# A change to a kernel

A Trainium2 kernel in Tile for eight cores. Each change is traced through the code before it is run; then its result is given, and at the end why.

## The inputs

From the reference program:

~~~python
kernel_name = 'mk_conv_preact_d2_conv_nchw256_d268d0'
~~~

The reference program's inputs, by name, type and shape, before any split over the cores:

~~~text
x: bfloat16 [32, 256, 32, 32]
L0_conv_weight: bfloat16 [256, 256, 3, 3]
L0_conv_bias: bfloat16 [256]
L1_conv_w1: bfloat16 [64, 256]
L1_conv_bn_gamma: bfloat16 [64]
L1_conv_bn_beta: bfloat16 [64]
L1_conv_bn_mean: bfloat16 [64]
L1_conv_bn_var: bfloat16 [64]
L1_conv_w2: bfloat16 [784, 64]
L1_conv_b2: bfloat16 [784]
~~~

## The kernel

This version passes the check below.

~~~python
import numpy as np
import concourse.bass as bass
from concourse import mybir
from concourse import replica_groups as RG
from concourse.dve_ops import TENSOR_ADD_SAT
from concourse.libnrt import PhysicalAddress
BF = mybir.dt.bfloat16
F16 = mybir.dt.float16
F32 = mybir.dt.float32
AF = mybir.ActivationFunctionType
ALU = mybir.AluOpType
NI = 4
HW = 1024
RB, CB = 11, 4
NW = RB * CB
PS = 24
Q = 126
FMAX = 65504.0
def input_shard_spec():
    return {"x": (("core_a", "core_b", "hbm"), None, None, None)}
def weave(*streams):
    steps = [(p, n, g) for n, (g, ps) in enumerate(st for st in streams if st) for p in ps]
    for _, _, g in sorted(steps, key=lambda e: (e[0], e[1])):
        next(g, None)
def kernel(tc, ins, outs):
    nc = tc.nc
    out = outs[0]
    x = ins["x"]
    gmat = np.zeros((128, 128), np.float32)
    for c in range(128):
        gmat[c, (c // 8) * 8:(c // 8) * 8 + 8] = 1.0 / 8.0
    par = (np.arange(128) // 16) % 2
    const = np.concatenate([gmat, (par == 0)[:, None], (par == 1)[:, None], np.eye(128)], axis=1).astype(np.float32)
    const_d = nc.inline_tensor(const)
    with tc.tile_pool(name="land", bufs=1, space=bass.MemoryType.DRAM) as dpool, \
            tc.sbuf_pool(name="persist", bufs=1) as pp, \
            tc.sbuf_pool(name="work", bufs=2) as wk, \
            tc.psum_pool(name="ps_cv", bufs=2) as ps_cv, \
            tc.psum_pool(name="ps_gen", bufs=4) as ps_gen, \
            tc.psum_pool(name="ps_c", bufs=1) as ps_c:
        land = [dpool.tile([8, 256, HW], BF, name=f"land{i}") for i in range(NI)]
        xt = [pp.tile([128, 2, HW], BF, name=f"x{i}") for i in range(NI)]
        with tc.collective(replica_groups=[list(range(8))], shared_outs=[l[:] for l in land], sems=2 * NI + 2) as cc:
            def xload(i):
                nc.scalar.dma_start(out=xt[i][:], in_=x[i].rearrange("(h c) y w -> c h (y w)", h=2))
            cst = pp.tile([128, 258], F32, name="cst")
            wpool_cm = tc.sbuf_pool(name="wload", bufs=1)
            wpool = wpool_cm.__enter__()
            wraw = [wpool.tile([128, 2304], BF, name=f"wraw{i}") for i in range(2)]
            wq = [wpool.tile([128, 2304], F16, name=f"wq{i}") for i in range(2)]
            wv = ins["L0_conv_weight"]
            for h in range(2):
                nc.sync.dma_start(out=xt[0][:, h, :], in_=x[0, 128 * h:128 * h + 128].rearrange("c y w -> c (y w)"))
            nc.scalar.dma_start(out=cst[:], in_=const_d[:])
            for oh in range(2):
                nc.sync.dma_start(out=wraw[oh][:], in_=wv[oh * 128:(oh + 1) * 128].rearrange("o c i j -> o (c i j)"))
            w1raw = pp.tile([128, 256], BF, name="w1raw")
            w2raw = pp.tile([98, 8, 128], BF, name="w2raw")
            b2raw = pp.tile([16, 49], BF, name="b2raw")
            cbb = pp.tile([128, 2], BF, name="cbb")
            bnb = pp.tile([128, 4], BF, name="bnb")
            ae = [pp.tile([128, 2, 34, 2, 17], F16, name=f"ae{i}") for i in range(2)]
            V = [pp.tile([128, 2, 4, 34, 16], F16, name=f"V{i}") for i in range(2)]
            zpad = [pp.tile([128, 2, CB, 39, 14], BF, name=f"zpad{i}") for i in range(2)]
            yt = [pp.tile([128, CB, 33, 8], BF, name=f"yt{i}") for i in range(2)]
            wp = pp.tile([128, 16, 168], BF, name="wp")
            bp = pp.tile([16, 168], BF, name="bp")
            xw = [pp.tile([128, 3, 4, CB, 128], BF, name=f"xw{k}") for k in range(2)]
            with nc.allow_non_contiguous_dma(reason="small parameter loads"):
                nc.sync.dma_start(out=cbb[:], in_=ins["L0_conv_bias"].rearrange("(h c) -> c h", h=2))
                for d in range(2):
                    nc.sync.dma_start(out=w2raw[:, :, 64 * d:64 * d + 64],
                                      in_=ins["L1_conv_w2"].rearrange("(t r) o -> r t o", r=98))
                    nc.sync.dma_start(out=w1raw[64 * d:64 * d + 64, :], in_=ins["L1_conv_w1"][:, :])
                for d in range(2):
                    for n, nm in enumerate(("bn_gamma", "bn_beta", "bn_mean", "bn_var")):
                        nc.sync.dma_start(out=bnb[64 * d:64 * d + 64, n:n + 1],
                                          in_=ins["L1_conv_" + nm].rearrange("(c o) -> c o", o=1))
                nc.sync.dma_start(out=b2raw[:], in_=ins["L1_conv_b2"].rearrange("(g k) -> g k", g=16))
            for k in range(2):
                for r in (0, 33):
                    nc.gpsimd.memset(ae[k][:, :, r], 0.0)
                nc.gpsimd.memset(ae[k][:, :, 1:33, 1, 0:1], 0.0)
                nc.gpsimd.memset(ae[k][:, :, 1:33, 0, 0:1], 0.0)
                nc.gpsimd.memset(ae[k][:, :, 1:33, :, 16:17], 0.0)
            nc.gpsimd.memset(wp[:], 0.0)
            nc.gpsimd.memset(bp[:], 0.0)
            for k in range(2):
                for h in range(2):
                    nc.gpsimd.memset(zpad[k][:, h, :, 0:3], 0.0)
                    nc.gpsimd.memset(zpad[k][:, h, :, 35:39], 0.0)
                    nc.gpsimd.memset(zpad[k][:, h, 0, 3:35, 0:3], 0.0)
                    nc.gpsimd.memset(zpad[k][:, h, 3, 3:35, 11:14], 0.0)
                nc.gpsimd.memset(yt[k][:, :, 32, :], 0.0)
                nc.gpsimd.memset(xw[k][64:128, 1, 3], 0.0)
            gm = cst[:, 0:128]
            m0, m1 = cst[:, 128:129], cst[:, 129:130]
            idf = cst[:, 130:258]
            warmw = pp.tile([128, 512], BF, name="warmw")
            nc.vector.memset(warmw[:], 0.0)
            eps = pp.tile([128, 2], F32, name="eps")
            nc.vector.memset(eps[:, 0:1], 1e-5)
            nc.vector.memset(eps[:, 1:2], 0.25e-5)
            warm = pp.tile([128, 1], F32, name="warm")
            nc.scalar.activation(warm[:], eps[:, 0:1], AF.Sqrt)
            ident = pp.tile([128, 128], BF, name="ident")
            nc.vector.tensor_copy(ident[:], idf)
            idq = {}
            for v in (0.5, 0.25, -0.25):
                idq[v] = pp.tile([128, 128], F16, name=f"idq{len(idq)}")
                nc.vector.tensor_scalar(idq[v][:], idf, v, None, ALU.mult)
            cbias = pp.tile([128, 2], F32, name="cbias")
            def stats(src, tag, var_scale, eps_col, sc):
                st = wk.tile([128, 2, 2, 6], F32, name="st" + tag)
                mv = wk.tile([128, 2, 2], F32, name="mv" + tag)
                for h in range(2):
                    for k in range(2):
                        nc.vector.bn_stats(st[:, h, k, :], src[:, h, 512 * k:512 * k + 512])
                    yield
                for h in range(2):
                    nc.vector.bn_aggr(mv[:, h, :], st[:, h, :, :])
                sq = wk.tile([128, 2], F32, name="sq" + tag)
                nc.vector.tensor_tensor(sq[:], mv[:, :, 0], mv[:, :, 0], ALU.mult)
                nc.vector.tensor_tensor(mv[:, :, 1], mv[:, :, 1], sq[:], ALU.add)
                yield
                ps = ps_gen.tile([128, 512], F32, name="gen")
                nc.tensor.matmul(ps[:, 0:4], gm, mv[:].rearrange("p h s -> p (h s)"), start=True, stop=True)
                yield
                gv = wk.tile([128, 2, 2], F32, name="gv" + tag)
                nc.vector.tensor_copy(gv[:].rearrange("p h s -> p (h s)"), ps[:, 0:4])
                nc.vector.tensor_tensor(sq[:], gv[:, :, 0], gv[:, :, 0], ALU.mult)
                nc.vector.tensor_tensor(sq[:], gv[:, :, 1], sq[:], ALU.subtract)
                nc.vector.tensor_scalar(sq[:], sq[:], 0.0, None, ALU.max)
                nc.scalar.activation(sq[:], sq[:], AF.Sqrt, bias=eps[:, eps_col:eps_col + 1], scale=var_scale)
                yield
                nc.vector.reciprocal(sc[:, :, 0], sq[:])
                nc.vector.scalar_tensor_tensor(sc[:, :, 1], gv[:, :, 0], -1.0, sc[:, :, 0], ALU.mult, ALU.mult)
                yield
            U = [pp.tile([128, 24, 128], F16, name=f"U{oh}") for oh in range(2)]
            TAPS = (((0, 0.5),), ((0, 0.25), (1, 0.25), (2, 0.25)), ((0, 0.25), (1, -0.25), (2, 0.25)), ((2, 0.5),))
            combos = [(k, ch, i) for k in range(4) for ch in range(2) for i in range(3)]
            def clip_steps(oh):
                for q in range(2):
                    sl = slice(1152 * q, 1152 * q + 1152)
                    nc.vector.tensor_scalar(wq[oh][:, sl], wraw[oh][:, sl], FMAX, -FMAX, ALU.min, ALU.max)
            def prep_conv_w(oh):
                wvw = wq[oh][:].rearrange("o (c t) -> o c t", t=9)
                for n0 in range(0, 24, 4):
                    ps = ps_gen.tile([128, 4, 128], F32, name="gen")
                    for u in range(4):
                        k, ch, i = combos[n0 + u]
                        for m, (j, v) in enumerate(TAPS[k]):
                            nc.tensor.matmul(ps[:, u, :], wvw[:, ch * 128:ch * 128 + 128, 3 * i + j], idq[v][:],
                                             start=(m == 0), stop=(m == len(TAPS[k]) - 1))
                    if (n0 // 4) % 2:
                        nc.vector.tensor_copy(U[oh][:, n0:n0 + 4, :], ps[:])
                    else:
                        nc.scalar.copy(U[oh][:, n0:n0 + 4, :], ps[:])
                    yield
            w1T = pp.tile([128, 2, 128], BF, name="w1T")
            bnsc = pp.tile([128, 2], F32, name="bnsc")
            ab = pp.tile([Q, 16, PS], BF, name="ab")
            def prep_involution():
                ps = ps_gen.tile([128, 4, 256], BF, name="gen")
                for h in range(2):
                    nc.tensor.transpose(ps[:, 0, h * 128:h * 128 + 128], w1raw[:, h * 128:h * 128 + 128], ident[:])
                nc.vector.tensor_copy(w1T[:].rearrange("p h o -> p (h o)"), ps[:, 0, :])
                yield
                ps = ps_gen.tile([128, 1024], BF, name="gen")
                for t in range(8):
                    nc.tensor.transpose(ps[:, 98 * t:98 * t + 98], w2raw[:, t, :], ident[0:98, 0:98])
                nc.vector.tensor_copy(wp[:].rearrange("p g (a b) -> p g a b", b=14)[:, :, 2:9, 7:14],
                                      ps[:, 0:784].rearrange("p (g i j) -> p g i j", g=16, i=7))
                nc.vector.tensor_copy(bp[:].rearrange("p (a b) -> p a b", b=14)[:, 2:9, 7:14],
                                      b2raw[:].rearrange("g (i j) -> g i j", i=7))
                yield
                ps = ps_gen.tile([128, 512], F32, name="gen")
                for r in range(3):
                    for s in range(8):
                        off = 14 * (2 - r) + 7 - s
                        nc.tensor.matmul(ps[0:Q, (r * 8 + s) * 16:(r * 8 + s) * 16 + 16],
                                         bp[:, off:off + Q], ident[0:16, 0:16], start=True, stop=True)
                nc.vector.tensor_copy(ab[:].rearrange("p g s -> p s g"), ps[0:Q, 0:384].rearrange("p (s g) -> p s g", g=16))
                bnf = pp.tile([128, 4], F32, name="bnf")
                nc.vector.tensor_copy(bnf[:], bnb[:])
                sd = pp.tile([128, 2], F32, name="sd")
                nc.scalar.activation(sd[:, 0:1], bnf[:, 3:4], AF.Sqrt, bias=eps[:, 0:1])
                nc.vector.reciprocal(sd[:, 1:2], sd[:, 0:1])
                nc.vector.tensor_tensor(bnsc[:, 0:1], bnf[:, 0:1], sd[:, 1:2], ALU.mult)
                nc.vector.tensor_tensor(sd[:, 0:1], bnf[:, 2:3], bnsc[:, 0:1], ALU.mult)
                nc.vector.tensor_tensor(bnsc[:, 1:2], bnf[:, 1:2], sd[:, 0:1], ALU.subtract)
                yield
            xbs = {}
            def pre_steps(i):
                X = xt[i]
                e = ae[i % 2]
                sc = wk.tile([128, 2, 2], F32, name="sca")
                yield from stats(X, "a", 0.25, 1, sc)
                for h in range(2):
                    xr = X[:, h, :].rearrange("p (y w e) -> p y w e", y=32, e=2)
                    for par_ in range(2):
                        o = e[:, h, 1:33, 1 - par_, par_:par_ + 16]
                        nc.scalar.activation(o, xr[:, :, :, par_], AF.Identity, bias=sc[:, h, 1:2], scale=sc[:, h, 0:1])
                yield
                E0, E1 = e[:, :, :, 0, 0:16], e[:, :, :, 0, 1:17]
                O0, O1 = e[:, :, :, 1, 0:16], e[:, :, :, 1, 1:17]
                for k, (a, b, op) in enumerate(((E0, E1, ALU.subtract), (O0, E1, ALU.add), (E1, O0, ALU.subtract), (O1, O0, ALU.subtract))):
                    eng = nc.vector if k < (3 if i == 0 else 2) else nc.gpsimd
                    eng.tensor_tensor(V[i % 2][:, :, k], a, b, op)
                yield
                xb = wk.tile([128, 2, HW], F32, name="xb")
                xbs[i] = xb
                for h in range(2):
                    nc.scalar.activation(xb[:, h, :], X[:, h, :], AF.Identity, bias=cbias[:, h:h + 1])
                yield
            def w16(a):
                return a.rearrange("p (a b) -> p a b", a=16)
            def conv_steps(i, oh):
                X = xt[i]
                v = V[i % 2]
                def finish(rh, bank, c1, t):
                    u = wk.tile([128, 256], F32, name="u")
                    q = wk.tile([128, 16, 16, 2], F16, name="q")
                    nc.vector.custom_op(TENSOR_ADD_SAT, out=q[:, :, :, 0], in0=w16(t[:]), in1=w16(bank[1][:, 0, :]), s0=FMAX, s1=-FMAX)
                    nc.vector.tensor_tensor(u[:], c1[:], bank[1][:, 0, :], ALU.subtract)
                    nc.vector.custom_op(TENSOR_ADD_SAT, out=q[:, :, :, 1], in0=w16(u[:]), in1=w16(bank[1][:, 1, :]), s0=FMAX, s1=-FMAX)
                    sl = slice(512 * rh, 512 * rh + 512)
                    nc.gpsimd.tensor_tensor(X[:, oh, sl], q[:].rearrange("p a b c -> p (a b c)"), xbs[i][:, oh, sl], ALU.add)
                todo = None
                for rh in range(2):
                    bank = [ps_cv.tile([128, 2, 256], F32, name="cv") for _ in range(2)]
                    for b in range(2):
                        for k in (2 * b, 2 * b + 1):
                            for n in range(6):
                                ch, ti = divmod(n, 3)
                                nc.tensor.matmul(bank[b][:, k % 2, :], U[oh][:, 6 * k + n, :],
                                                 v[:, ch, k, 16 * rh + ti:16 * rh + ti + 16, :],
                                                 start=(n == 0), stop=(n == 5))
                        if b == 0:
                            if todo:
                                finish(*todo)
                        else:
                            c1 = wk.tile([128, 256], F32, name="c1")
                            t = wk.tile([128, 256], F32, name="t")
                            nc.scalar.copy(c1[:], bank[0][:, 1, :])
                            nc.vector.tensor_tensor(t[:], bank[0][:, 0, :], c1[:], ALU.add)
                            todo = (rh, bank, c1, t)
                        yield
                finish(*todo)
                yield
            def mid_steps(i):
                X = xt[i]
                zp = zpad[i % 2]
                y = yt[i % 2]
                sc = wk.tile([128, 2, 2], F32, name="scb")
                yield from stats(X, "b", 1.0, 0, sc)
                for hh in range(2):
                    xr = X[:, hh, :].rearrange("p (y w) -> p y w", y=32)
                    for cb in range(CB):
                        lo, hi = max(0, 8 * cb - 3), min(32, 8 * cb + 11)
                        o = zp[:, hh, cb, 3:35, lo - 8 * cb + 3:hi - 8 * cb + 3]
                        eng = nc.gpsimd if (hh == 1 and i > 0) else nc.vector
                        eng.tensor_scalar(o, xr[:, :, lo:hi], sc[:, hh, 0:1], sc[:, hh, 1:2], ALU.mult, ALU.add)
                yield
                for rh in range(2):
                    ps = ps_gen.tile([128, 512], F32, name="gen")
                    for hh in range(2):
                        nc.tensor.matmul(ps[:], w1T[:, hh, :], zp[:, hh, :, 3 + 16 * rh:19 + 16 * rh, 3:11],
                                         start=(hh == 0), stop=(hh == 1))
                    nc.scalar.activation(y[:, :, 16 * rh:16 * rh + 16, :], ps[:].rearrange("p (c y w) -> p c y w", c=CB, y=16),
                                         AF.Relu, bias=bnsc[:, 1:2], scale=bnsc[:, 0:1])
                    yield
            def win_steps(i, h, xwt):
                zp = zpad[i % 2]
                for bp2 in range(2):
                    px = ps_gen.tile([128, 2, CB, 128], BF, name="gen")
                    for u in range(2):
                        blk = 2 * bp2 + u
                        for cb in range(CB):
                            nc.tensor.transpose(px[0:Q, u, cb, :], zp[:, h, cb, 9 * blk:9 * blk + 9, :].rearrange("p a b -> p (a b)"), ident[:])
                    yield
                    nc.vector.tensor_copy(xwt[0:Q, 0, 2 * bp2:2 * bp2 + 2], px[0:Q])
                    if bp2 == 0:
                        yield
                nc.sync.dma_start(out=xwt[0:84, 1, 0:4], in_=xwt[42:126, 0, 0:4])
                nc.sync.dma_start(out=xwt[84:126, 1, 0:3], in_=xwt[0:42, 0, 1:4])
                nc.sync.dma_start(out=xwt[0:42, 2, 0:3], in_=xwt[84:126, 0, 0:3])
                nc.sync.dma_start(out=xwt[42:126, 2, 0:3], in_=xwt[0:84, 0, 1:4])
                yield
            def gen_steps(i, h, A, split):
                y = yt[i % 2]
                yv = y[:].rearrange("o cb (rb r) s -> o r s rb cb", r=3)
                Af = A[:].rearrange("q g s w -> q (g s) w")
                chunks = [(k, min(11, 192 - k)) for k in range(0, 192, 11)]
                for c0 in range(0, len(chunks), 4):
                    quad = chunks[c0:c0 + 4]
                    tiles = [ps_gen.tile([128, 11, NW], F32, name="gen") for _ in quad]
                    for p0 in range(0, len(quad), 2):
                        for j in range(11):
                            for u in range(2):
                                k0, n = quad[p0 + u]
                                if j >= n:
                                    continue
                                g, s = divmod(k0 + j, PS)
                                r, s = divmod(s, 8)
                                lo = 64 * u
                                off = 14 * (2 - r) + 7 - s
                                nc.tensor.matmul(tiles[p0 + u][:, j, :], wp[lo:lo + 64, 8 * h + g, off:off + 128],
                                                 yv[lo:lo + 64, r, s, :, :], start=True, stop=True)
                    for u, (k0, n) in enumerate(quad):
                        if split and u in (1, 3) and c0 in (0, 8, 12):
                            nc.vector.tensor_copy(Af[:, k0:k0 + n, :], tiles[u][0:Q, 0:n, :])
                        else:
                            nc.scalar.copy(Af[:, k0:k0 + n, :], tiles[u][0:Q, 0:n, :])
                    yield
            def con_steps(i, h, A, xwt):
                X = xt[i]
                for r0 in range(0, RB, 4):
                    rbs = range(r0, min(r0 + 4, RB))
                    pc = ps_c.tile([128, 2, 2, 8, 32], F32, name="pc")
                    for rb in rbs:
                        b, rr = divmod(rb - r0, 2)
                        for cb in range(CB):
                            w = rb * CB + cb
                            ops = [(pc[32 * t:32 * t + 32, b, :, 3 * rr:3 * rr + 3, 8 * cb:8 * cb + 8],
                                    xwt[0:Q, rb % 3, rb // 3, cb, 32 * t:32 * t + 32]) for t in range(4)]
                            for t, (o, l) in enumerate(ops):
                                nc.tensor.matmul(o, l, ab[:, 8 * h + 2 * t:8 * h + 2 * t + 2, :], start=True, stop=False,
                                                 tile_position=(0, 32 * t))
                            for t, (o, l) in enumerate(ops):
                                nc.tensor.matmul(o, l, A[:, 2 * t:2 * t + 2, :, w], start=False, stop=True,
                                                 tile_position=(0, 32 * t))
                    yield
                    tt = wk.tile([128, 2, 192], F32, name="tt")
                    pv = [pc[:, :, g2, 0:6, :].rearrange("p b r c -> p b (r c)") for g2 in range(2)]
                    if r0 + 4 <= RB:
                        pieces = [(slice(0, 2), 192, 96 * r0)]
                    else:
                        pieces = [(slice(0, 1), 192, 96 * r0), (slice(1, 2), 64, 96 * r0 + 192)]
                    for bs, n, px0 in pieces:
                        nb = bs.stop - bs.start
                        xs = X[:, h, px0:px0 + nb * n].rearrange("p (b n) -> p b n", b=nb)
                        nc.vector.scalar_tensor_tensor(tt[:, bs, 0:n], pv[0][:, bs, 0:n], m0, xs, ALU.mult, ALU.add)
                        nc.vector.scalar_tensor_tensor(xs, pv[1][:, bs, 0:n], m1, tt[:, bs, 0:n], ALU.mult, ALU.add)
                    yield
            ov = out.rearrange("(r i) c y w -> i r c (y w)", i=NI)
            def exchange(sends, collects):
                def cut(t, piece):
                    _, c0, cn, p0, pn, _ = piece
                    return t[c0:c0 + cn, p0:p0 + pn]
                def mine(piece):
                    i, c0, cn, p0, pn, _ = piece
                    if cn == 256:
                        return xt[i][:, :, p0:p0 + pn]
                    return xt[i][:, c0 // 128, p0:p0 + pn]
                def split(t, piece):
                    return t.rearrange("(h p) x -> p h x", h=2) if piece[2] == 256 else t
                for arm in tc.SwitchCoreId([mybir.EngineType.Pool], n=128):
                    r = arm.logical % 8
                    base = arm.logical - r
                    phys = [RG.logical_to_physical_core_id(base + c, 0) for c in range(8)]
                    pa = PhysicalAddress.from_phys(phys[0], node_id=0)
                    if r != 0:
                        mask = RG.get_dma_mask_from_physical(arm.pa.phys, phys[0])
                        for pc in sends:
                            cc.remote_dma(split(cut(land[pc[0]][r], pc), pc), mine(pc), remote_sem=cc.sems[pc[5]],
                                          pid=pa.pnc, routing_id=pa.rid, dma_engine_mask=mask)
                    else:
                        cc.wait_entry_barrier(synchronizes=[l[:] for l in land])
                        tot = sum(bin(RG.get_dma_mask_from_physical(phys[c], phys[0])).count("1") for c in range(1, 8))
                        for pc in sends:
                            nc.gpsimd.dma_start(split(cut(ov[pc[0], 0], pc), pc), mine(pc))
                        for pc in collects:
                            i, c0, cn, p0, pn, sm = pc
                            cc.wait_inc(cc.sems[sm], tot, acquire=[land[i][:, c0:c0 + cn, p0:p0 + pn]])
                            nc.gpsimd.dma_start(ov[i, 1:8, c0:c0 + cn, p0:p0 + pn], land[i][1:8, c0:c0 + cn, p0:p0 + pn])
            pieces = [(n // 2, 128 * (n % 2), 128, 0, HW, n) for n in range(2 * NI - 1)]
            last = [(NI - 1, 128, 128, 384 * k, min(384, HW - 384 * k), 2 * NI - 1 + k) for k in range(3)]
            def move(n):
                exchange([pieces[n]], [pieces[n - 1]] if n else [])
                yield
            apool_box = []
            def drain(g):
                for _ in g:
                    pass
            def warm_pe(n):
                ps = ps_gen.tile([128, 512], F32, name="gen")
                for _ in range(n):
                    nc.tensor.matmul(ps[:], warmw[:, 0:128], warmw[:], start=True, stop=True)
            def body():
                warm_pe(9)
                pre0 = pre_steps(0)
                next(pre0)
                next(pre0)
                clip_steps(0)
                next(pre0)
                next(pre0)
                next(pre0)
                next(pre0)
                next(pre0)
                weave((prep_conv_w(0), (1, 2, 3, 4, 5, 6)), (pre0, (3.5,)))
                xload(1)
                clip_steps(1)
                nc.vector.tensor_copy(cbias[:], cbb[:])
                next(pre0)
                pre1 = pre_steps(1)
                weave((conv_steps(0, 0), (0, 2, 4, 6, 8)), (prep_conv_w(1), (1, 1.5, 3, 3.5, 5, 5.5)),
                      (pre1, (4.2, 5.2, 6.1, 6.2, 7.8, 7.9)))
                xload(2)
                wpool_cm.__exit__(None, None, None)
                apool_box.append(tc.sbuf_pool(name="abuf", bufs=3, reuse_waits="tile"))
                apool = apool_box[0].__enter__()
                weave((conv_steps(0, 1), (0, 2, 4, 6, 8)), (pre1, (1.2, 3.2, 5.2)), (prep_involution(), (2.4, 4.4, 6.4)))
                xload(3)
                weave((conv_steps(1, 0), (0, 2, 4, 6, 8)), (mid_steps(0), (1.1, 1.2, 2.1, 2.2, 4.2, 4.3, 4.9, 8.2, 8.3)))
                prev = None
                for s in range(2 * NI):
                    i, h = divmod(s, 2)
                    A = apool.tile([Q, 8, PS, NW], BF, name="A")
                    unit = s + 3
                    cv = conv_steps(*divmod(unit, 2)) if unit < 2 * NI else None
                    pre = pre_steps(unit // 2 + 1) if (unit % 2 == 1 and unit // 2 + 1 < NI) else None
                    mid = mid_steps(i + 1) if (h == 1 and i + 1 < NI) else None
                    weave((gen_steps(i, h, A, s >= 5), (0, 2, 4, 6, 8)),
                          cv and (cv, (0.5, 2.5, 4.5, 6.5, 8.5)),
                          prev and (con_steps(*prev), (0.8, 1.5, 2.8, 3.5, 4.8, 5.5)),
                          (win_steps(i, h, xw[h]), (0.7, 1.6, 2.6, 3.2)),
                          pre and (pre, (0.2, 1.2, 1.4, 2.55, 3.3, 3.9, 4.2, 5.2, 7)),
                          mid and (mid, (0.2, 1.2, 1.4, 2.55, 3.3, 3.9, 4.2, 7.1, 7.2)),
                          s and (move(s - 1), (6,)))
                    prev = (i, h, A, xw[h])
                con = con_steps(*prev)
                for k in range(3):
                    next(con)
                    next(con)
                    exchange([last[k]], [last[k - 1]] if k else pieces[-1:])
                exchange([], [last[-1]])
            with tc.manual_schedule():
                body()
            apool_box[0].__exit__(None, None, None)
~~~

## The check

Each version is built for the chip and then run in the instruction-level simulator with its race detector on. The run must end, and the outputs must be finite and agree with the reference within bounds. A version can fail by a data race, a semaphore race, a deadlock, NaN or inf, wrong values, a read of memory that it has not written, or a refusal by the build. The simulator fills memory that was never written with NaN and refuses most reads of bytes that still belong to an earlier tile. Tile gives a tile its slot at its first write; tiles of one tag take their slots in the order in which the code first writes them, while other ready work may be reordered; a deadlock over slots is found when the kernel is built.

## Change 1, to the kernel above

~~~diff
--- before.py
+++ after.py
@@ -201,7 +201,7 @@
                     for par_ in range(2):
                         o = e[:, h, 1:33, 1 - par_, par_:par_ + 16]
                         nc.scalar.activation(o, xr[:, :, :, par_], AF.Identity, bias=sc[:, h, 1:2], scale=sc[:, h, 0:1])
-                yield
+                        yield
                 E0, E1 = e[:, :, :, 0, 0:16], e[:, :, :, 0, 1:17]
                 O0, O1 = e[:, :, :, 1, 0:16], e[:, :, :, 1, 1:17]
                 for k, (a, b, op) in enumerate(((E0, E1, ALU.subtract), (O0, E1, ALU.add), (E1, O0, ALU.subtract), (O1, O0, ALU.subtract))):
@@ -211,8 +211,8 @@
                 xb = wk.tile([128, 2, HW], F32, name="xb")
                 xbs[i] = xb
                 for h in range(2):
-                    nc.scalar.activation(xb[:, h, :], X[:, h, :], AF.Identity, bias=cbias[:, h:h + 1])
-                yield
+                    nc.gpsimd.tensor_scalar(xb[:, h, :], X[:, h, :], cbias[:, h:h + 1], None, ALU.add)
+                    yield
             def w16(a):
                 return a.rearrange("p (a b) -> p a b", a=16)
             def conv_steps(i, oh):
@@ -398,19 +398,18 @@
                 next(pre0)
                 next(pre0)
                 next(pre0)
-                weave((prep_conv_w(0), (1, 2, 3, 4, 5, 6)), (pre0, (3.5,)))
+                weave((prep_conv_w(0), (1, 2, 3, 4, 5, 6)), (pre0, (1.5, 2.5, 3.5, 4.5, 4.6)))
                 xload(1)
                 clip_steps(1)
                 nc.vector.tensor_copy(cbias[:], cbb[:])
-                next(pre0)
                 pre1 = pre_steps(1)
                 weave((conv_steps(0, 0), (0, 2, 4, 6, 8)), (prep_conv_w(1), (1, 1.5, 3, 3.5, 5, 5.5)),
-                      (pre1, (4.2, 5.2, 6.1, 6.2, 7.8, 7.9)))
+                      (pre0, (1.1, 1.2)), (pre1, (4.2, 5.2, 6.1, 6.2, 7.8, 7.9)))
                 xload(2)
                 wpool_cm.__exit__(None, None, None)
                 apool_box.append(tc.sbuf_pool(name="abuf", bufs=3, reuse_waits="tile"))
                 apool = apool_box[0].__enter__()
-                weave((conv_steps(0, 1), (0, 2, 4, 6, 8)), (pre1, (1.2, 3.2, 5.2)), (prep_involution(), (2.4, 4.4, 6.4)))
+                weave((conv_steps(0, 1), (0, 2, 4, 6, 8)), (pre1, (1.2, 2.2, 3.2, 4.2, 5.2, 5.4, 5.6)), (prep_involution(), (2.4, 4.4, 6.4)))
                 xload(3)
                 weave((conv_steps(1, 0), (0, 2, 4, 6, 8)), (mid_steps(0), (1.1, 1.2, 2.1, 2.2, 4.2, 4.3, 4.9, 8.2, 8.3)))
                 prev = None
@@ -425,7 +424,7 @@
                           cv and (cv, (0.5, 2.5, 4.5, 6.5, 8.5)),
                           prev and (con_steps(*prev), (0.8, 1.5, 2.8, 3.5, 4.8, 5.5)),
                           (win_steps(i, h, xw[h]), (0.7, 1.6, 2.6, 3.2)),
-                          pre and (pre, (0.2, 1.2, 1.4, 2.55, 3.3, 3.9, 4.2, 5.2, 7)),
+                          pre and (pre, (0.2, 1.2, 1.4, 2.55, 3.3, 3.9, 4.2, 4.55, 6.2, 6.3, 6.55, 6.6, 6.7)),
                           mid and (mid, (0.2, 1.2, 1.4, 2.55, 3.3, 3.9, 4.2, 7.1, 7.2)),
                           s and (move(s - 1), (6,)))
                     prev = (i, h, A, xw[h])
@@ -435,6 +434,6 @@
                     next(con)
                     exchange([last[k]], [last[k - 1]] if k else pieces[-1:])
                 exchange([], [last[-1]])
-            with tc.manual_schedule():
+            with tc.manual_schedule(engines={mybir.EngineType.PE,mybir.EngineType.DVE,mybir.EngineType.Pool,mybir.EngineType.SP}):
                 body()
             apool_box[0].__exit__(None, None, None)
~~~

### Trace

1. The diff, hunk by hunk.
   - First hunk: the `yield` after the four ScalarE activations moves into the `par_` loop. This touches the step count of `pre_steps` and `ae[i % 2]`.
   - Second hunk: the `xb` copy leaves ScalarE's `activation` for `nc.gpsimd.tensor_scalar(..., cbias[:, h:h + 1], None, ALU.add)`, and its `yield` moves into the `h` loop. This touches `xb` (tag `xb`, 2 slots), `X` and `cbias`.
   - Third hunk: `pre0` gets the positions `(1.5, 2.5, 3.5, 4.5, 4.6)` in the first weave. The lone `next(pre0)` after `tensor_copy(cbias...)` goes. `pre0` joins the next weave at `(1.1, 1.2)`, and `pre1` gets seven positions in the third weave.
   - Fourth hunk: the `pre` list in the main loop grows from 9 to 13 entries.
   - Fifth hunk: `manual_schedule` names PE, DVE, Pool and SP, leaving ScalarE out.

2. Count the steps of `pre_steps`. `stats` yields once per `h` (2), after the `sq` add (3), after the matmul (4), after the Sqrt (5) and after `sc` (6). Before the change came activations (7), V (8) and xb (9). After it, the activations are 7, 8, 9 and 10, V is 11, `xb` h=0 is 12 and `xb` h=1 is 13. The total is 13.

3. Compare the totals of the position lists with 13. `pre1` gets 6 + 7 = 13. The main-loop list has 13 entries. `pre0` gets two `next` calls before `clip_steps(0)`, five after it, five in the weave and two in the next weave: 2 + 5 + 5 + 2 = 14. One call is in excess. `next(g, None)` hides exhaustion, so no exception shows it. The question is which code each `pre0` call now reaches.

4. Run `pre0` by hand. Calls 1 to 6 finish `stats`. Call 7, the last plain `next(pre0)` before the weave, runs the activation h=0, par 0. In the old code this call ran all four.
   - At 1.5, call 8 runs h=0, par 1.
   - At 2.5, call 9 runs h=1, par 0.
   - At 3.5, call 10 runs h=1, par 1.
   - At 4.5, call 11 issues the four V operations.
   - At 4.6, call 12 allocates `xb`, sets `xbs[0]` and issues `nc.gpsimd.tensor_scalar(xb[:, 0, :], X[:, 0, :], cbias[:, 0:1], None, ALU.add)`.

5. Who writes `cbias` before that? The tile is made by `cbias = pp.tile([128, 2], F32, name="cbias")` with no write beside it. `cbb` is the bf16 landing tile of the DMA, a different tile. The only write of `cbias` in the printed kernel is `nc.vector.tensor_copy(cbias[:], cbb[:])` in `body`. It stands after the weave, after `xload(1)` and after `clip_steps(1)`. Call 12 is inside the weave and so is traced earlier.

6. Could a dependency put the copy first all the same? Dependencies follow the traced order of accesses. The Pool read is traced first, so the later VectorE copy is a write after that read and must come behind it. The reorder freedom of ready work cannot lift the copy ahead. Pool and DVE are both in the `engines` set, so their issue order is the code's own. The old code was safe here because its `xb` step was call 9, the removed `next(pre0)` that stood directly after the `tensor_copy`. The read therefore meets 4 bytes per partition that nothing wrote, on every schedule.

7. What follows from it? `cbias` is in the `persist` pool and has never been written, so the simulator has NaN there or rejects the access. If the builder gives a slot only at first write, the read of a tile without one can be rejected already at the build. The printed lines do not show which check speaks first. In each case the cause is the read of unwritten memory. Had it run on, NaN would go through `xb[:, 0, :]` into `X[:, 0]` by `finish` of `conv_steps(0, 0)`.

8. The second half: at 1.1 in the second weave, call 13 issues `xb` h=1 with `cbias[:, 1:2]`. This comes after the `tensor_copy`, so that column is written. Call 14 at 1.2 only ends the generator. The first `finish` of `conv_steps(0, 0)` comes at position 4, so `xb[:, 1]` is issued long before any use.

9. Operand legality of the new Pool operation: `X` is bf16 in SBUF, `xb` is fp32 in SBUF and the scalar is an fp32 [128, 1] in SBUF. There is no PSUM operand, which is what the Trainium skill's PSUM page bars GpSimd from. The GPSIMD page's ordering warning (consecutive Pool instructions are no barrier between cores) does not bite, because each partition's input is of that same partition.

10. Other lists. `pre1` in the third weave: activations at 1.2, 2.2, 3.2 and 4.2, V at 5.2, `xb` at 5.4 and 5.6. `conv_steps(1, 0)` starts only in the following weave, so `V[1]` and `xbs[1]` precede their readers, and `cbias` is by then written.

11. Main loop, s = 0: unit is 3, so `pre_steps(2)` runs. Six stats steps end at 3.9, activations fall at 4.2, 4.55, 6.2 and 6.3, V at 6.55, `xb` at 6.6 and 6.7. It writes `V[0]` and `ae[0]`, while `conv_steps(1, 1)` reads `V[1]`. `conv_steps(2, 0)` is s = 1, later. For `xb`, image 2 takes the slot of `xbs[0]`, whose last reader `conv_steps(0, 1)` is already traced. The last such trip, s = 2, runs `pre_steps(3)` the same way on parity 1.

12. Freeing ScalarE from manual order: its operations still carry the tracked dependencies on tiles. The `gen` tag is first written by PE, which stays in code order. Nothing in the printed lines shows a cycle over slots here.

13. Weighing. Steps 4 to 6 give one fault, certain on every schedule: the Pool read of `cbias[:, 0:1]` at position 4.6 before its only write. The remaining places close. The forecast is failure by a read of never-written memory, with NaN, or a build refusal on the same read, as the lesser alternatives.

Verdict before the run: it reads memory that it has not written, or goes out of bounds (chance of passing: 3 in 100).

### Result

The version read memory that it had not written, or went out of bounds.

~~~text
concourse.bass_interp.WorkerFailure: Worker process crashed during simulation: 1 (exit code 1), 2 (exit code 1), 3 (exit code 1), 4 (exit code 1), 5 (exit code 1), 6 (exit code 1), 7 (exit code 1), 8 (exit code 1)
Worker 1 raised RuntimeError: Attempt to read data for sbuf tensor cbias_214 (id: 39) accessed memory that's uninitialized
(The other workers' errors are in this exception's `raised`, and on stderr.)
~~~

## Trying a fix

Steps 4 to 6 found this fault: the message's `cbias_214` is the `cbias` that `pre0`'s twelfth call reads at 4.6, before its only write. The extra position is step 3's fourteenth call; without 4.6, both `xb` steps follow the copy.

~~~diff
--- before.py
+++ after.py
@@ -399,5 +399,5 @@
                 next(pre0)
                 next(pre0)
-                weave((prep_conv_w(0), (1, 2, 3, 4, 5, 6)), (pre0, (1.5, 2.5, 3.5, 4.5, 4.6)))
+                weave((prep_conv_w(0), (1, 2, 3, 4, 5, 6)), (pre0, (1.5, 2.5, 3.5, 4.5)))
                 xload(1)
                 clip_steps(1)
~~~

`pre0` now gets 2 + 5 + 4 + 2 = 13 calls. V still comes at 4.5, before `conv_steps(0, 0)`; the two `xb` steps fall at 1.1 and 1.2, after the copy into `cbias` and before the first `finish` at 4. No space changes. The remaining risk is a fault hidden behind the first one, above all from ScalarE outside the manual order, though its tracked dependencies remain. A pass is likely. Chance of passing: 86 in 100.

The patched version passed the check.

The run confirms that the order is now sound under this check; the patched version was not run on a chip. The patch cures the fault: the first `xb` half moves from 4.6 to 1.1 of the next weave, behind the copy, and the second half from 1.1 to 1.2. Position 4.6 itself made the twelfth call; the fourteenth call fell at 1.2, and dropping 4.6 brings the count to 13. The patch gives up only those earlier places and keeps both halves on Pool. Issuing the `cbias` copy before the first weave would be another place to mend; no run tested it.

## Why change 1 failed

By the kernel's own dataflow, a tile has to be written in traced order before it is read; dependencies follow that order, so a later copy can only wait behind the read. Before the change, the removed `next(pre0)` directly after the `cbias` copy was the `xb` step and protected it.

A chip would be harmed: it would add whatever those bytes held to `xb[:, 0]`, hence to image 0's channels 0 to 127.

The trace in hindsight. Steps 4 to 6 decided it and hold. The recount in steps 2 and 3 holds too, and the patched version makes it 13 calls for 13 steps. Step 7 left open whether the build, a NaN or the uninitialized-read check would speak first; the result settles that the program was built and the simulator rejected the read. Step 12 rested on what the printed lines did not show about slots; the patched version, which keeps the `engines` set, settles that no deadlock over slots arises there. The run showed no second fault.

To carry over. When yields are moved or added in a generator driven by counted `next` calls and position lists, recount which step each call reaches, and check that every step reading a tile written by code outside the generator still falls after that write.
